# A change to a kernel

A Trainium2 kernel in raw Bass for eight cores. Each change is traced through the code before it is run; then its result is given, and at the end why.

## The inputs

The reference program's inputs, by name, type and shape, before any split over the cores:

~~~text
dense_ctx: float32 [1024, 16]
ids: int32 [1024, 32]
tbl_0: float32 [12500, 64]
tbl_1: float32 [125000, 64]
tbl_2: float32 [1250, 64]
tbl_3: float32 [125000, 64]
tbl_4: float32 [125000, 64]
tbl_5: float32 [1000, 64]
tbl_6: float32 [1250, 64]
tbl_7: float32 [1000, 64]
tbl_8: float32 [1250, 64]
tbl_9: float32 [1250, 64]
tbl_10: float32 [12500, 64]
tbl_11: float32 [1000, 64]
tbl_12: float32 [1000, 64]
tbl_13: float32 [1000, 64]
tbl_14: float32 [12500, 64]
tbl_15: float32 [1250, 64]
tbl_16: float32 [12500, 64]
tbl_17: float32 [1250, 64]
tbl_18: float32 [1250, 64]
tbl_19: float32 [1250, 64]
tbl_20: float32 [1250, 64]
tbl_21: float32 [12500, 64]
tbl_22: float32 [12500, 64]
tbl_23: float32 [1000, 64]
tbl_24: float32 [1000, 64]
tbl_25: float32 [12500, 64]
tbl_26: float32 [1000, 64]
tbl_27: float32 [1000, 64]
tbl_28: float32 [1000, 64]
tbl_29: float32 [1250, 64]
tbl_30: float32 [1250, 64]
tbl_31: float32 [1000, 64]
W_top1: float32 [208, 512]
b_top1: float32 [512]
W_top2: float32 [512, 256]
b_top2: float32 [256]
W_top3: float32 [256, 1]
L0_rec_w0: float32 [128, 1024]
L0_rec_b0: float32 [128]
L0_rec_w1: float32 [128, 2048]
L0_rec_b1: float32 [128]
~~~

## The kernel

This version passes the check below. Lines that stand in the diff are not repeated here, as marked.

~~~python
from contextlib import ExitStack
import numpy as np
import concourse.bass as bass
from concourse import mybir
F32 = mybir.dt.float32
F32R = mybir.dt.float32r
I32 = mybir.dt.int32
ALU = mybir.AluOpType
ACT = mybir.ActivationFunctionType
AXIS = mybir.AxisListType
CORES = 8
P = 128
FIELDS = 32
DIM = 64
HID = 64
DIRECT = 64
OUT = HID + DIRECT
N = 512
SPT = N // DIM
HALF = FIELDS // 2
GATHERS = FIELDS * SPT // P
X_ROWS = 2 * FIELDS
GROUPS = P // FIELDS
RIGHTS = FIELDS // GROUPS
UNIT = RIGHTS // 2
LEFTS = HID // FIELDS
PLAIN = (0, 0)
SPLIT = ((0, UNIT), (1, 0), (1, UNIT))
NSPLIT = len(SPLIT)
LEFT0_STEP = 4
X_SLOTS = 3
# ... lines 32 to 53 stand in the diff
    with ExitStack() as ctx:
        def sb(name, shape, dt=F32):
            return ctx.enter_context(nc.sbuf_tensor(name, shape, dt))
        def ps(name, shape):
            return ctx.enter_context(nc.psum_tensor(name, shape, F32))
        def sem(name):
            return ctx.enter_context(nc.semaphore(name))
        id_base = sb("id_base", [P, GATHERS * TILES + GATHERS], I32)
        table_rows = sb("table_rows", [P, GATHERS * TILES], I32)
        rows = sb("rows", [P, TILES, GATHERS, DIM])
        xrot = sb("xrot", [P, X_SLOTS, RIGHTS, N])
        xoth = sb("xoth", [P, OTHER_SLOTS, N])
# ... lines 66 to 71 stand in the diff
        zps = sb("zps", [P, STACK_SLOTS, N], F32R)
        zp = sb("zp", [P, UNIT, N])
        z = sb("z", [P, NSPLIT, UNIT, N])
        zh = sb("zh", [P, NSPLIT, UNIT, N], F32R)
        zl = sb("zl", [P, NSPLIT, UNIT, N], F32R)
        sum_low = sb("sum_low", [P, S])
        sum_high = sb("sum_high", [P, S])
        w0 = sb("w0", [P, KINDS, OUT])
        wp = sb("wp", [P, PAIR_TILES, OUT], F32R)
        w1p = sb("w1p", [P, UNIT, OUT])
        w1h = sb("w1h", [P, NSPLIT, UNIT, OUT], F32R)
        w1l = sb("w1l", [P, NSPLIT, UNIT, OUT], F32R)
        cols = sb("cols", [P, columns.shape[1]])
# ... lines 85 to 94 stand in the diff
        bias0 = cols[:, 0:1]
        bias1 = cols[:, 1:2]
        biasA = cols[:, 2:2 + M1]
        biasB = cols[:, 2 + M1:2 + M1 + M2]
        wC = cols[:, 2 + M1 + M2:2 + M1 + 2 * M2]
        y0 = ps("y0", [P, N])
        other = ps("other", [P, N])
        y1 = ps("y1", [P, 2, N])
        left = ps("left", [P, 2, LEFTS, N])
        topA = left[:, :, :, :].rearrange("p s l n -> p (s l) n")
        ids_in = sem("ids_in")
        rows_known = sem("rows_known")
        gathered = [sem(f"gathered{t}") for t in range(TILES)]
        x_written = [sem(f"x_written{t}") for t in range(TILES)]
        w0_in = sem("w0_in")
        cols_in = sem("cols_in")
# ... lines 111 to 121 stand in the diff
        other_ready = sem("other_ready")
        alone_in = [sem(f"alone_in{t}") for t in range(ALONE)]
        alone_made = sem("alone_made")
        set_in = sem("set_in")
        set_made = sem("set_made")
        set_high = sem("set_high")
        set_low = sem("set_low")
        stack_in = [sem(f"stack_in{s}") for s in range(STACK_SLOTS)]
        left_ready = [sem(f"left_ready{i}") for i in range(LEFTS)]
        z0_made = sem("z0_made")
        plain_made = sem("plain_made")
        z_made = [sem(f"z_made{i}") for i in range(NSPLIT)]
        z_high = [sem(f"z_high{i}") for i in range(NSPLIT)]
        z_low = [sem(f"z_low{i}") for i in range(NSPLIT)]
        l0_done = sem("l0_done")
        plain_done = sem("plain_done")
        high_done = [sem(f"high_done{i}") for i in range(NSPLIT)]
        low_done = [sem(f"low_done{i}") for i in range(NSPLIT)]
        direct_relu = sem("direct_relu")
        direct_summed = sem("direct_summed")
        last_relu = sem("last_relu")
        last_summed = sem("last_summed")
        hA_mm = sem("hA_mm")
        hA_ready = [sem(f"hA_ready{e}") for e in range(2)]
        hB_mm = sem("hB_mm")
        hB_ready = sem("hB_ready")
        y_mm = sem("y_mm")
        y_ready = sem("y_ready")
        y_out = sem("y_out")
        X_LOADS = GROUPS * 16
        OTHER_LOADS = GROUPS * 16
        STACK_LOADS = 3 * 16
        LEFT_PARTS = (2, 4)
        LAST = TILES - 1
        block = ctx.enter_context(nc.Block())
        def at_least(eng, s, value):
            if value > 0:
                eng.wait_ge(s, value)
        def view(ap, offset, dims):
            return bass.AP(ap.tensor, ap.offset + offset, [list(ap.ap[0])] + [list(d) for d in dims])
        def x_rows(t, row, dims):
# ... lines 163 to 168 stand in the diff
        def load_other(eng, t):
            for g in range(GROUPS):
                eng.dma_start(xoth[FIELDS * g:FIELDS * (g + 1), t % OTHER_SLOTS, :],
                              x_rows(t, LEFT0_STEP * g, [[N, FIELDS], [1, N]])).then_inc(other_in[t % OTHER_SLOTS], 16)
        @block.gpsimd
        def _(pool):
            pool.wait_ge(ids_in, 16)
            nc.gpsimd.tensor_tensor(
                table_rows[:].rearrange("p (t g) -> p t g", g=GATHERS),
                id_base[:, 0:GATHERS * TILES].rearrange("p (t g) -> p t g", g=GATHERS),
                view(id_base[:], GATHERS * TILES, [[0, TILES], [1, GATHERS]]),
                ALU.add).then_inc(rows_known, 1)
            pool.wait_ge(rows_known, 1)
            def gather(t, g):
                n = GATHERS * t + g
                pool.indirect_dma_start(
                    out=rows[:, t, g, :], out_offset=None, in_=table,
                    in_offset=bass.IndirectOffsetOnAxis(ap=table_rows[:, n:n + 1], axis=0),
                ).then_inc(gathered[t], 16)
            def low1(i, t):
                pool.wait_ge(z_high[i], t + 1)
                at_least(pool, low_done[i], t)
                nc.gpsimd.tensor_tensor(zl[:, i, :, :], z[:, i, :, :], zh[:, i, :, :].bitcast(F32),
                                        ALU.subtract).then_inc(z_low[i], 1)
            for t in range(EARLY_GATHERS):
                for g in range(GATHERS):
                    gather(t, g)
            for t in range(TILES):
                low1(0, t)
                if t + EARLY_GATHERS < TILES:
                    gather(t + EARLY_GATHERS, 0)
                if t < LAST:
                    low1(1, t)
                if t + EARLY_GATHERS < TILES:
                    gather(t + EARLY_GATHERS, 1)
                if t < LAST - 1:
                    low1(2, t)
        @block.sync
        def _(sp):
            sp.dma_start(id_base[:], ids).then_inc(ids_in, 16)
            def load_x(t, halves):
                s = t % X_SLOTS
                for h in halves:
                    for g in range(GROUPS):
                        src = x_rows(t, RIGHTS * g + UNIT * h, [[N, FIELDS], [1, UNIT * N]])
# ... lines 214 to 223 stand in the diff
                    both = [[N, HALF], [X_ROWS * N, PAIR_TILES], [1, N]]
                    sp.dma_start(xlow[g:g + PAIR_ROWS, :], x_rows(PAIR_TILES * n, 0, both)).then_inc(set_in, 16)
                    sp.dma_start(xhigh[g:g + PAIR_ROWS, :], x_rows(PAIR_TILES * n, HALF, both)).then_inc(set_in, 16)
            def stack_pair(n):
                k = next(k for k, s in enumerate(SETS) if n in s)
                g = PAIR_ROWS * SETS[k].index(n)
                s = n % STACK_SLOTS
                sp.wait_ge(set_high, k + 1)
                sp.wait_ge(set_low, k + 1)
                if n > SETS[0][0] + 1:
                    sp.wait_ge(l0_done, PAIR_TILES * (n - 1))
                for part, source in enumerate((zqh, zqh, zql)):
                    sp.dma_start(zps[PAIR_ROWS * part:PAIR_ROWS * (part + 1), s, :].bitcast(F32),
# ... lines 237 to 274 stand in the diff
                    sp.wait_ge(x_written[u], 32)
                    sp.wait_ge(other_ready, u - OTHER_SLOTS + 1)
                    load_other(sp, u)
                    sp.wait_ge(z_made[NSPLIT - 1], t + 1)
                    load_x(u, range(2))
                if t + 1 in SET_AT:
                    k = SET_AT.index(t + 1)
# ... lines 282 to 288 stand in the diff
                        sp.wait_ge(x_written[u], 32)
                    sp.dma_start(sum_low[DIRECT:LOW, :], dense).then_inc(top_in, 16)
                    sp.dma_start(wA[0:LOW, 0, :], W_top1[0:LOW, :]).then_inc(top_in, 16)
                    sp.dma_start(wA[:, 1, :], W_top1[LOW:LOW + OUT, :]).then_inc(top_in, 16)
                    sp.dma_start(wB, W_top2.rearrange("(m p) n -> p m n", p=P)).then_inc(top_in, 16)
            sp.wait_ge(y_ready, 1)
            sp.dma_start(out.rearrange("b a -> a b"), yrow[0:1, :]).then_inc(y_out, 16)
# ... lines 296 to 310 stand in the diff
                nc.scalar.activation(other[:], xoth[:, t % OTHER_SLOTS, :], ACT.Copy).then_inc(other_ready, 1)
            def hidden_out(t, i):
                act.wait_ge(l0_done, t + 1)
                at_least(act, z_made[0 if i == 0 else NSPLIT - 1], t - 1)
                pieces = ((0, 0, HID), (HID, 0, HID)) if i == 0 else tuple(
                    (FIELDS * g, FIELDS * (1 - g % 2), FIELDS) for g in range(GROUPS))
                for dst, h, n in pieces:
                    nc.scalar.activation(left[dst:dst + n, t % 2, i, :], y0[DIRECT + h:DIRECT + h + n, :], ACT.Relu,
                                         bias=bias0[DIRECT + h:DIRECT + h + n, :]).then_inc(left_ready[i], 1)
            def direct_out(t):
                act.wait_ge(l0_done, t + 1)
                nc.scalar.activation(y0[0:DIRECT, :], y0[0:DIRECT, :], ACT.Relu,
                                     bias=bias0[0:DIRECT, :]).then_inc(direct_relu, 1)
            def last_out(t):
                act.wait_ge(low_done[NSPLIT - 1], t + 1)
                nc.scalar.activation(y1[:, t % 2, :], y1[:, t % 2, :], ACT.Relu, bias=bias1).then_inc(last_relu, 1)
            def round1(i, t):
                act.wait_ge(z_made[i], t + 1)
                at_least(act, high_done[i], t)
                at_least(act, z_low[i], t)
                nc.scalar.activation(zh[:, i, :, :], z[:, i, :, :], ACT.Copy).then_inc(z_high[i], 1)
            def round_set(k):
# ... lines 333 to 367 stand in the diff
                nc.scalar.activation(hA[:, m, :], topA[:, m, 0:S], ACT.Relu,
                                     bias=biasA[:, m:m + 1]).then_inc(hA_ready[0], 1)
            for m in range(M2):
                act.wait_ge(hB_mm, m + 1)
                nc.scalar.activation(hB[:, m, :], (y0 if m else other)[:, 0:S], ACT.Relu,
                                     bias=biasB[:, m:m + 1]).then_inc(hB_ready, 1)
            act.wait_ge(y_mm, 1)
# ... lines 375 to 408 stand in the diff
                nc.vector.tensor_tensor(zq[mine, :], xlow[mine, :], xhigh[mine, :], ALU.mult).then_inc(set_made, 1)
            def low_set(k):
# ... lines 411 to 417 stand in the diff
                                        ALU.subtract).then_inc(set_low, 1)
            def operands(unit, t):
# ... lines 420 to 431 stand in the diff
                nc.vector.tensor_tensor(z[:, i, :, :], hidden, x, ALU.mult).then_inc(z_made[i], 1)
            def low1(i, t):
                dve.wait_ge(z_high[i], t + 1)
                at_least(dve, low_done[i], t)
                nc.vector.tensor_tensor(zl[:, i, :, :], z[:, i, :, :], zh[:, i, :, :].bitcast(F32),
                                        ALU.subtract).then_inc(z_low[i], 1)
            def sum_direct(t):
                dve.wait_ge(direct_relu, t + 1)
                nc.vector.reduce_sum(sum_low[0:DIRECT, t * SPT:(t + 1) * SPT],
                                     y0[0:DIRECT, :].rearrange("p (a d) -> p a d", d=DIM),
                                     axis=AXIS.X).then_inc(direct_summed, 1)
            def sum_last(t):
                dve.wait_ge(last_relu, t + 1)
# ... lines 445 to 461 stand in the diff
                if t in SET_AT:
                    products_set(SET_AT.index(t))
# ... lines 464 to 469 stand in the diff
            low1(1, LAST)
            low1(2, LAST)
            sum_last(LAST)
            for m in range(1, M1, 2):
                dve.wait_ge(hA_mm, m + 1)
                nc.vector.tensor_scalar(hA[:, m, :], topA[:, m, 0:S], biasA[:, m:m + 1], 0.0, op0=ALU.add,
                                        op1=ALU.max).then_inc(hA_ready[1], 1)
        @block.tensor
        def _(pe):
            def layer0(t):
                if t:
                    for i in range(LEFTS):
                        pe.wait_ge(left_ready[i], t * LEFT_PARTS[i])
                    pe.wait_ge(direct_summed, t)
                for j in range(UNIT):
                    pe.wait_ge(z0_made, 2 * t + j * 2 // UNIT + 1)
                    nc.tensor.matmul(y0[:], w0[:, j, :], z0[:, j, :], start=(j == 0), stop=False)
# ... lines 487 to 503 stand in the diff
                pe.wait_ge(z_high[i], t + 1)
                for j in range(UNIT):
                    for w in (w1h, w1l):
                        mm = nc.tensor.matmul(y1[:, t % 2, :], w[:, i, j, :], zh[:, i, j, :], start=False, stop=False)
                mm.then_inc(high_done[i], 1)
            def layer1_low(i, t):
                pe.wait_ge(z_low[i], t + 1)
                for j in range(UNIT):
# ... lines 512 to 535 stand in the diff
                    pe.wait_ge(top_in, 4 * 16)
                    pe.wait_ge(direct_summed, TILES)
                    pe.wait_ge(z_made[NSPLIT - 1], TILES)
                    for m in range(M1):
# ... lines 540 to 547 stand in the diff
            for m in range(M1):
                nc.tensor.matmul(topA[:, m, 0:S], wA[:, 1, m * P:(m + 1) * P], sum_high[:], start=False,
                                 stop=True).then_inc(hA_mm, 1)
            for a in range(M1):
                pe.wait_ge(hA_ready[a % 2], a // 2 + 1)
                for m in range(M2):
                    mm = nc.tensor.matmul((y0 if m else other)[:, 0:S], wB[:, a, m * P:(m + 1) * P], hA[:, a, :],
                                          start=(a == 0), stop=(a == M1 - 1))
                    if a == M1 - 1:
                        mm.then_inc(hB_mm, 1)
            for m in range(M2):
                pe.wait_ge(hB_ready, m + 1)
                mm = nc.tensor.matmul(y1[0:1, 0, 0:S], wC[:, m:m + 1], hB[:, m, :],
                                      start=(m == 0), stop=(m == M2 - 1))
            mm.then_inc(y_mm, 1)
def pair_fields():
    g, q = (a.reshape(P, 1) for a in np.unravel_index(np.arange(P), (GROUPS, FIELDS)))
    j = np.arange(UNIT).reshape(1, UNIT)
    left = np.broadcast_to((LEFT0_STEP * g + q) % FIELDS, (P, UNIT))
# ... lines 567 to 575 stand in the diff
    from concourse.bass_utils import run_bass_kernel_spmd
    a = {name: np.asarray(value) for name, value in inputs.items()}
    ids, dense = a["ids"], a["dense_ctx"]
    B = ids.shape[0]
    S = B // CORES
    TILES = S // SPT
    tables = [a[f"tbl_{f}"] for f in range(FIELDS)]
    table = np.concatenate(tables, axis=0)
    starts = np.cumsum([0] + [t.shape[0] for t in tables[:-1]]).astype(np.int32)
    base = np.repeat(starts.reshape(GATHERS, HALF), SPT, axis=1).T
    def direct_first(w):
        return np.concatenate([w[HID:], w[:HID]], axis=0)
# ... lines 588 to 594 stand in the diff
    units = [w1[FIELDS * ((g + i) % LEFTS) + q, (RIGHTS * g + first + j + q) % FIELDS] for i, first in (PLAIN,) + SPLIT]
    w1_blocks = np.ascontiguousarray(np.stack(units, axis=1))
    W1 = a["W_top1"]
    W_top1 = np.concatenate([W1[:DIRECT], W1[DIRECT + OUT:], W1[DIRECT:DIRECT + OUT]], axis=0)
    W_top2 = np.ascontiguousarray(a["W_top2"])
    columns = np.concatenate([direct_first(a["L0_rec_b0"]).reshape(P, 1), a["L0_rec_b1"].reshape(P, 1),
                              a["b_top1"].reshape(-1, P).T, a["b_top2"].reshape(-1, P).T,
                              a["W_top3"].reshape(-1, P).T], axis=1)
    columns = np.ascontiguousarray(columns)
    maps = []
    for core in range(CORES):
# ... lines 606 to 619 stand in the diff
~~~

## The check

Each version is built for the chip and then run in the instruction-level simulator with its race detector on. The run must end, and the outputs must be finite and agree with the reference within bounds. A version can fail by a data race, a semaphore race, a deadlock, NaN or inf, wrong values, a read of memory that it has not written, or a refusal by the build. The simulator fills memory that was never written with NaN and refuses most reads of bytes that still belong to an earlier tile. The race detector takes semaphore waits and drains, with what follows from them, as order. Queue order serves between TensorE's matmuls and transposes, except in the row-tile case below; on another engine it does not order a compute instruction's write after an earlier compute instruction's read, whatever the distance. It also counts as data races, when nothing orders them, two engines on one PSUM bank and 32-partition quadrant, reads included; two matmuls from different row tiles of one tiling mode into one bank and quadrant; and two Pool instructions in which different Q7 cores both read or both write the same 16 partitions, the cores being counted from each operand's start partition. A wait on an engine's compute instruction covers its earlier compute instructions. Most reads of SBUF or PSUM bytes last written under another tensor's name are refused, padding included.

## Change 1, to the kernel above

~~~diff
--- before.py
+++ after.py
@@ -32,22 +32,25 @@
 OTHER_SLOTS = 2
 STACK_SLOTS = 2
 PAIR_TILES = 2
-ALONE = PAIR_TILES
-SETS = ((1, 2, 3), (4, 5), (6, 7))
-SET_AT = (0, 5, 9)
+ALONE = 2 * PAIR_TILES
+SETS = ((2, 3, 4), (5, 6, 7))
+SET_AT = (2, 8)
 PAIR_ROWS = HALF * PAIR_TILES
 STACK = 3 * PAIR_ROWS
 EARLY_GATHERS = 10
 EARLY_WRITES = 8
-WARM_BEFORE, WARM_BETWEEN = 7, 14
-def build(nc, ids, table, w0_pairs, w1_blocks, W_top1, W_top2, columns, dense, out):
+KIND_ALONE = UNIT
+KIND_STACK = UNIT + 1
+FIRST_KINDS = UNIT + 1
+KINDS = FIRST_KINDS + PAIR_TILES
+WARM_BEFORE, WARM_BETWEEN = 7, 2
+def build(nc, ids, table, w0_pairs, w0_stacks, w1_blocks, W_top1, W_top2, columns, dense, out):
     S = dense.shape[1]
     DENSE = dense.shape[0]
     TILES = S // SPT
     H1, H2 = W_top1.shape[1], W_top2.shape[1]
     M1, M2 = H1 // P, H2 // P
     LOW = DIRECT + DENSE
-    KINDS = UNIT + PAIR_TILES + 1
     assert FIELDS * 2 == HID == DIM and HALF * SPT == P and TILES % PAIR_TILES == 0
     assert M1 == 2 * LEFTS and M2 == 2 and LOW <= P and TILES > EARLY_GATHERS > EARLY_WRITES
     x_dram = nc.dram_tensor("x_rows", (TILES, X_ROWS, N), F32, kind="Internal").ap()
@@ -66,6 +69,7 @@
         xlow = sb("xlow", [P, N])
         xhigh = sb("xhigh", [P, N])
         z0 = sb("z0", [P, UNIT, N])
+        za = sb("za", [P, N])
         zq = sb("zq", [P, N])
         zqh = sb("zqh", [P, N], F32R)
         zql = sb("zql", [P, N], F32R)
@@ -85,10 +89,10 @@
         hA = sb("hA", [P, M1, S])
         hB = sb("hB", [P, M2, S])
         yrow = sb("yrow", [1, S])
-        flat = z[:, :, :, :].rearrange("p i j n -> p (i j n)")
-        PAIRS = KINDS * OUT
-        w0_ab = flat[:, 0:2 * PAIRS].rearrange("p (e k o) -> p e k o", e=2, k=KINDS)
-        w1s = flat[:, 2 * PAIRS:2 * PAIRS + NSPLIT * UNIT * OUT].rearrange("p (i j o) -> p i j o", i=NSPLIT, j=UNIT)
+        flat = z[:, :, :, :].rearrange("p i j n -> p i (j n)")
+        w0_ab = flat[:, 1, 0:2 * FIRST_KINDS * OUT].rearrange("p (e k o) -> p e k o", e=2, k=FIRST_KINDS)
+        w1s = flat[:, 2, 0:NSPLIT * UNIT * OUT].rearrange("p (i j o) -> p i j o", i=NSPLIT, j=UNIT)
+        w0_st = hA[:, :, :].rearrange("p m s -> p (m s)").rearrange("p (e k o) -> p e k o", e=2, k=PAIR_TILES)
         flat_rows = rows[:, :, :, :].rearrange("p t g d -> p (t g d)")
         wA = flat_rows[:, 0:2 * H1].rearrange("p (k n) -> p k n", k=2)
         wB = flat_rows[:, 2 * H1:2 * H1 + M1 * H2].rearrange("p (m n) -> p m n", m=M1)
@@ -111,11 +115,14 @@
         w1_in = sem("w1_in")
         w1p_in = sem("w1p_in")
         top_in = sem("top_in")
+        w0_stack_in = sem("w0_stack_in")
         w0_folded = sem("w0_folded")
+        stack_folded = sem("stack_folded")
         wp_high = sem("wp_high")
         wp_low = sem("wp_low")
         w1_high = sem("w1_high")
         w1_low = sem("w1_low")
+        x_start_in = [sem(f"x_start_in{h}") for h in range(2)]
         x_first_in = [sem(f"x_first_in{s}") for s in range(X_SLOTS)]
         x_second_in = [sem(f"x_second_in{s}") for s in range(X_SLOTS)]
         other_in = [sem(f"other_in{s}") for s in range(OTHER_SLOTS)]
@@ -163,6 +170,15 @@
             return bass.AP(x_dram.tensor, x_dram.offset + (t * X_ROWS + row) * N, [list(d) for d in dims])
         def set_pairs_before(k):
             return sum(len(s) for s in SETS[:k])
+        def first_loads(t):
+            return (t // X_SLOTS + (1 if t % X_SLOTS else 0)) * X_LOADS
+        def second_loads(t):
+            return (t // X_SLOTS + 1) * X_LOADS
+        def load_alone(eng, t):
+            g = FIELDS * t
+            for part, row in ((xlow, 0), (xhigh, HALF)):
+                eng.dma_start(part[g:g + FIELDS, :],
+                              x_rows(t, row, [[N, FIELDS], [1, N]])).then_inc(alone_in[t], 16)
         def write_x(eng, t, copy):
             dst = x_rows(t, copy * FIELDS, [[DIM, P], [HALF * N, GATHERS], [1, DIM]])
             eng.dma_start(dst, rows[:, t, :, :]).then_inc(x_written[t], 16)
@@ -214,10 +230,12 @@
                         sp.dma_start(
                             xrot[FIELDS * g:FIELDS * (g + 1), s, UNIT * h:UNIT * (h + 1), :].rearrange("p j n -> p (j n)"),
                             src).then_inc((x_second_in if h else x_first_in)[s], 16)
-            def load_alone(t):
-                g = FIELDS * t
-                sp.dma_start(xlow[g:g + HALF, :], x_rows(t, 0, [[N, HALF], [1, N]])).then_inc(alone_in[t], 16)
-                sp.dma_start(xhigh[g:g + HALF, :], x_rows(t, HALF, [[N, HALF], [1, N]])).then_inc(alone_in[t], 16)
+            def load_start(h):
+                n = UNIT // 2
+                for g in range(GROUPS):
+                    src = x_rows(0, RIGHTS * g + n * h, [[N, FIELDS], [1, n * N]])
+                    sp.dma_start(xrot[FIELDS * g:FIELDS * (g + 1), 0, n * h:n * (h + 1), :].rearrange("p j n -> p (j n)"),
+                                 src).then_inc(x_start_in[h], 16)
             def load_set(k):
                 for m, n in enumerate(SETS[k]):
                     g = PAIR_ROWS * m
@@ -237,38 +255,39 @@
                                  source[g:g + PAIR_ROWS, :].bitcast(F32)).then_inc(stack_in[s], 16)
             sp.wait_ge(gathered[0], 16 * GATHERS)
             write_x(sp, 0, 0)
+            write_x(sp, 0, 1)
             sp.wait_ge(x_written[0], 32)
-            load_x(0, [0])
-            load_alone(0)
-            sp.wait_ge(gathered[1], 16 * GATHERS)
-            write_x(sp, 1, 0)
-            write_x(sp, 1, 1)
+            load_start(0)
+            load_start(1)
             load_x(0, [1])
             sp.wait_ge(x_written[1], 32)
             load_other(sp, 1)
+            load_alone(sp, 1)
             load_x(1, [0])
-            load_alone(1)
-            load_x(1, [1])
-            for t in range(2, EARLY_WRITES):
+            for t in range(2, 4):
                 sp.wait_ge(gathered[t], 16 * GATHERS)
                 for copy in range(2):
                     write_x(sp, t, copy)
-                if t == 3:
-                    sp.wait_ge(x_written[2], 32)
-                    sp.wait_ge(other_ready, 1)
-                    load_other(sp, 2)
-                    load_x(2, range(2))
-            for t in range(3, EARLY_WRITES):
-                sp.wait_ge(x_written[t], 32)
-            sp.wait_ge(alone_made, ALONE)
-            load_set(0)
+            load_x(1, [1])
+            sp.wait_ge(x_written[2], 32)
+            sp.wait_ge(other_ready, 1)
+            load_other(sp, 2)
+            load_alone(sp, 2)
+            load_x(2, [0])
+            sp.wait_ge(x_written[3], 32)
+            load_alone(sp, 3)
+            load_x(2, [1])
+            for t in range(4, EARLY_WRITES):
+                sp.wait_ge(gathered[t], 16 * GATHERS)
+                for copy in range(2):
+                    write_x(sp, t, copy)
             for t in range(TILES):
                 if t + EARLY_WRITES < TILES:
                     sp.wait_ge(gathered[t + EARLY_WRITES], 16 * GATHERS)
                     for copy in range(2):
                         write_x(sp, t + EARLY_WRITES, copy)
                 n = t // PAIR_TILES + 1
-                if t % PAIR_TILES == 0 and PAIR_TILES * n < TILES:
+                if t % PAIR_TILES == 0 and ALONE <= PAIR_TILES * n < TILES:
                     stack_pair(n)
                 if t + X_SLOTS < TILES:
                     u = t + X_SLOTS
@@ -282,7 +301,10 @@
                     for n in SETS[k]:
                         for u in range(PAIR_TILES * n, PAIR_TILES * (n + 1)):
                             sp.wait_ge(x_written[u], 32)
-                    sp.wait_ge(set_made, k)
+                    if k:
+                        sp.wait_ge(set_made, k)
+                    else:
+                        sp.wait_ge(alone_made, ALONE)
                     load_set(k)
                 if t == TILES - X_SLOTS:
                     for u in range(TILES):
@@ -296,15 +318,6 @@
             sp.wait_ge(y_out, 16)
         @block.scalar
         def _(act):
-            act.wait_ge(ids_in, 16)
-            act.dma_start(w0_ab, w0_pairs).then_inc(w0_in, 16)
-            act.dma_start(w1s, w1_blocks[:, 1:, :, :]).then_inc(w1_in, 16)
-            act.dma_start(cols[:], columns).then_inc(cols_in, 16)
-            act.dma_start(w1p[:], w1_blocks[:, 0, :, :]).then_inc(w1p_in, 16)
-            act.wait_ge(gathered[0], 16 * GATHERS)
-            write_x(act, 0, 1)
-            act.wait_ge(x_written[0], 32)
-            load_other(act, 0)
             def place_other(t):
                 act.wait_ge(other_in[t % OTHER_SLOTS], (t // OTHER_SLOTS + 1) * OTHER_LOADS)
                 at_least(act, z0_made, 2 * t)
@@ -333,35 +346,52 @@
                 act.wait_ge(set_made, k + 1)
                 if k:
                     for s in range(STACK_SLOTS):
-                        used = [n for n in range(SETS[k][0]) if n % STACK_SLOTS == s and n]
+                        used = [n for n in range(SETS[0][0], SETS[k][0]) if n % STACK_SLOTS == s]
                         act.wait_ge(stack_in[s], len(used) * STACK_LOADS)
                 rows_of = slice(0, PAIR_ROWS * len(SETS[k]))
                 nc.scalar.activation(zqh[rows_of, :], zq[rows_of, :], ACT.Copy).then_inc(set_high, 1)
-            act.wait_ge(w0_folded, 2)
-            nc.scalar.activation(wp[0:STACK, :, :], w0[0:STACK, UNIT:UNIT + PAIR_TILES, :], ACT.Copy).then_inc(wp_high, 1)
+            act.wait_ge(ids_in, 16)
+            act.dma_start(w0_ab, w0_pairs).then_inc(w0_in, 16)
+            nc.scalar.activation(hB[:, 0, 0:1], id_base[:, 0:1].bitcast(F32), ACT.Copy)
+            act.wait_ge(gathered[0], 16 * GATHERS)
+            act.dma_start(w1p[:], w1_blocks[:, 0, :, :]).then_inc(w1p_in, 16)
+            act.dma_start(cols[:], columns).then_inc(cols_in, 16)
+            act.dma_start(w1s, w1_blocks[:, 1:, :, :]).then_inc(w1_in, 16)
+            act.wait_ge(x_written[0], 32)
+            load_other(act, 0)
+            load_alone(act, 0)
+            place_other(0)
+            act.wait_ge(gathered[1], 16 * GATHERS)
+            for copy in range(2):
+                write_x(act, 1, copy)
+            act.dma_start(w0_st, w0_stacks).then_inc(w0_stack_in, 16)
             act.wait_ge(w1_in, 16)
             nc.scalar.activation(w1h[:], w1s, ACT.Copy).then_inc(w1_high, 1)
             act.wait_ge(cols_in, 16)
-            place_other(0)
-            place_other(1)
             hidden_out(0, 0)
             hidden_out(0, 1)
             direct_out(0)
+            act.wait_ge(stack_folded, 1)
+            nc.scalar.activation(wp[0:STACK, :, :], w0[0:STACK, KIND_STACK:KINDS, :], ACT.Copy).then_inc(wp_high, 1)
             for t in range(TILES):
                 round1(0, t)
                 if t:
                     last_out(t - 1)
-                if t + 2 < TILES:
-                    place_other(t + 2)
                 if t in SET_AT:
                     round_set(SET_AT.index(t))
                 round1(1, t)
-                if t + 1 < TILES:
+                if t == 0:
+                    place_other(1)
+                elif t + 1 < TILES:
                     hidden_out(t + 1, 0)
                 round1(2, t)
                 if t + 1 < TILES:
+                    if t == 0:
+                        hidden_out(t + 1, 0)
                     hidden_out(t + 1, 1)
                     direct_out(t + 1)
+                if t + 2 < TILES:
+                    place_other(t + 2)
             last_out(LAST)
             for m in range(0, M1, 2):
                 act.wait_ge(hA_mm, m + 1)
@@ -375,34 +405,31 @@
             nc.scalar.activation(yrow[0:1, :], y1[0:1, 0, 0:S], ACT.Copy).then_inc(y_ready, 1)
         @block.vector
         def _(dve):
-            dve.wait_ge(w0_in, 16)
-            nc.vector.tensor_tensor(w0[:], w0_ab[:, 0, :, :], w0_ab[:, 1, :, :], ALU.add).then_inc(w0_folded, 1)
-            dve.wait_ge(w0_folded, 1)
-            nc.vector.tensor_copy(w0[0:FIELDS, 0, :], w0_ab[0:FIELDS, 0, 0, :]).then_inc(w0_folded, 1)
-            dve.wait_ge(wp_high, 1)
-            mine = slice(PAIR_ROWS, 2 * PAIR_ROWS)
-            nc.vector.tensor_tensor(wp[mine, :, :], w0[mine, UNIT:UNIT + PAIR_TILES, :], wp[mine, :, :].bitcast(F32),
-                                    ALU.subtract).then_inc(wp_low, 1)
-            dve.wait_ge(w1_high, 1)
-            nc.vector.tensor_tensor(w1l[:], w1s, w1h[:].bitcast(F32), ALU.subtract).then_inc(w1_low, 1)
+            def low_stack():
+                dve.wait_ge(wp_high, 1)
+                mine = slice(PAIR_ROWS, 2 * PAIR_ROWS)
+                nc.vector.tensor_tensor(wp[mine, :, :], w0[mine, KIND_STACK:KINDS, :], wp[mine, :, :].bitcast(F32),
+                                        ALU.subtract).then_inc(wp_low, 1)
             def products0(t, halves=range(2)):
                 s = t % X_SLOTS
-                dve.wait_ge(x_first_in[s], (t // X_SLOTS + 1) * X_LOADS)
+                if t:
+                    dve.wait_ge(x_first_in[s], first_loads(t))
+                else:
+                    dve.wait_ge(x_start_in[halves[0]], X_LOADS)
                 dve.wait_ge(other_ready, t + 1)
                 at_least(dve, l0_done, t)
                 n = UNIT // 2 * len(halves)
                 mine = slice(halves[0] * UNIT // 2, halves[0] * UNIT // 2 + n)
                 nc.vector.tensor_tensor(z0[:, mine, :], view(other[:], 0, [[0, n], [1, N]]),
                                         xrot[:, s, mine, :], ALU.mult).then_inc(z0_made, len(halves))
-            def products_alone(t):
-                dve.wait_ge(alone_in[t], 32)
-                mine = slice(FIELDS * t, FIELDS * t + HALF)
-                nc.vector.tensor_tensor(zq[mine, :], xlow[mine, :], xhigh[mine, :], ALU.mult).then_inc(alone_made, 1)
+            def products_alone(tiles):
+                for t in tiles:
+                    dve.wait_ge(alone_in[t], 32)
+                mine = slice(FIELDS * tiles[0], FIELDS * (tiles[-1] + 1))
+                nc.vector.tensor_tensor(za[mine, :], xlow[mine, :], xhigh[mine, :], ALU.mult).then_inc(alone_made, len(tiles))
             def products_set(k):
                 dve.wait_ge(set_in, 32 * set_pairs_before(k + 1))
-                if k == 0:
-                    dve.wait_ge(l0_done, ALONE)
-                else:
+                if k:
                     dve.wait_ge(set_high, k)
                     dve.wait_ge(set_low, k)
                 mine = slice(0, PAIR_ROWS * len(SETS[k]))
@@ -411,7 +438,7 @@
                 dve.wait_ge(set_high, k + 1)
                 if k:
                     for s in range(STACK_SLOTS):
-                        used = [n for n in range(SETS[k][0]) if n % STACK_SLOTS == s and n]
+                        used = [n for n in range(SETS[0][0], SETS[k][0]) if n % STACK_SLOTS == s]
                         dve.wait_ge(stack_in[s], len(used) * STACK_LOADS)
                 mine = slice(0, PAIR_ROWS * len(SETS[k]))
                 nc.vector.tensor_tensor(zql[mine, :], zq[mine, :], zqh[mine, :].bitcast(F32),
@@ -420,12 +447,22 @@
                 i, first = unit
                 s = t % X_SLOTS
                 dve.wait_ge(left_ready[i], (t + 1) * LEFT_PARTS[i])
-                dve.wait_ge((x_second_in if first else x_first_in)[s], (t // X_SLOTS + 1) * X_LOADS)
+                if first:
+                    dve.wait_ge(x_second_in[s], second_loads(t))
+                elif t:
+                    dve.wait_ge(x_first_in[s], first_loads(t))
+                else:
+                    for h in range(2):
+                        dve.wait_ge(x_start_in[h], X_LOADS)
                 return view(left[:, t % 2, i, :], 0, [[0, UNIT], [1, N]]), xrot[:, s, first:first + UNIT, :]
-            def products_plain(t):
+            def products_plain(t, halves):
+                n = UNIT // halves
                 hidden, x = operands(PLAIN, t)
                 at_least(dve, plain_done, t)
-                nc.vector.tensor_tensor(zp[:], hidden, x, ALU.mult).then_inc(plain_made, 1)
+                for h in range(halves):
+                    mine = slice(n * h, n * (h + 1))
+                    nc.vector.tensor_tensor(zp[:, mine, :], hidden[:, mine, :], x[:, mine, :],
+                                            ALU.mult).then_inc(plain_made, 2 // halves)
             def products1(i, t):
                 hidden, x = operands(SPLIT[i], t)
                 at_least(dve, z_low[i], t)
@@ -445,17 +482,30 @@
                 nc.vector.reduce_sum(sum_high[:, t * SPT:(t + 1) * SPT],
                                      y1[:, t % 2, :].rearrange("p (a d) -> p a d", d=DIM),
                                      axis=AXIS.X).then_inc(last_summed, 1)
+            dve.wait_ge(w0_in, 16)
+            nc.vector.tensor_tensor(w0[:, 0:FIRST_KINDS, :], w0_ab[:, 0, :, :], w0_ab[:, 1, :, :], ALU.add).then_inc(w0_folded, 1)
+            dve.wait_ge(w0_folded, 1)
+            nc.vector.tensor_copy(w0[0:FIELDS, 0, :], w0_ab[0:FIELDS, 0, 0, :]).then_inc(w0_folded, 1)
             for half in range(2):
                 products0(0, [half])
-            for t in range(ALONE):
-                products_alone(t)
+            products_alone([0])
+            dve.wait_ge(w1_high, 1)
+            nc.vector.tensor_tensor(w1l[:], w1s, w1h[:].bitcast(F32), ALU.subtract).then_inc(w1_low, 1)
+            dve.wait_ge(w0_stack_in, 16)
+            nc.vector.tensor_tensor(w0[:, KIND_STACK:KINDS, :], w0_st[:, 0, :, :], w0_st[:, 1, :, :],
+                                    ALU.add).then_inc(stack_folded, 1)
             dve.wait_ge(w1_low, 1)
             for t in range(TILES):
-                products_plain(t)
+                products_plain(t, 1 if t else 2)
                 products1(0, t)
                 sum_direct(t)
-                if t + 1 < TILES:
-                    products0(t + 1)
+                if t == 0:
+                    low_stack()
+                else:
+                    if t == 1:
+                        products_alone([2, 3])
+                    if t + 1 < TILES:
+                        products0(t + 1)
                 if t == LAST:
                     low1(2, t - 1)
                 products1(1, t)
@@ -464,6 +514,9 @@
                 if t and t < LAST:
                     sum_last(t - 1)
                 products1(2, t)
+                if t == 0:
+                    products_alone([1])
+                    products0(1)
                 if t in SET_AT:
                     low_set(SET_AT.index(t))
             sum_last(LAST - 1)
@@ -487,17 +540,17 @@
                 if t < ALONE:
                     pe.wait_ge(alone_made, t + 1)
                     mine = slice(FIELDS * t, FIELDS * t + HALF)
-                    mm = nc.tensor.matmul(y0[:], w0[mine, UNIT + PAIR_TILES, :], zq[mine, :], start=False, stop=True)
+                    mm = nc.tensor.matmul(y0[:], w0[mine, KIND_ALONE, :], za[mine, :], start=False, stop=True)
                 else:
                     n = t // PAIR_TILES
                     s = n % STACK_SLOTS
-                    pe.wait_ge(stack_in[s], len([m for m in range(1, n + 1) if m % STACK_SLOTS == s]) * STACK_LOADS)
+                    pe.wait_ge(stack_in[s], len([m for m in range(SETS[0][0], n + 1) if m % STACK_SLOTS == s]) * STACK_LOADS)
                     mm = nc.tensor.matmul(y0[:], wp[0:STACK, t % PAIR_TILES, :], zps[0:STACK, s, :], start=False, stop=True)
                 mm.then_inc(l0_done, 1)
             def layer1_plain(t):
                 at_least(pe, last_summed, t - 1)
-                pe.wait_ge(plain_made, t + 1)
                 for j in range(UNIT):
+                    pe.wait_ge(plain_made, 2 * t + j * 2 // UNIT + 1)
                     mm = nc.tensor.matmul(y1[:, t % 2, :], w1p[:, j, :], zp[:, j, :], start=(j == 0), stop=False)
                 mm.then_inc(plain_done, 1)
             def layer1_high(i, t):
@@ -512,24 +565,27 @@
                     mm = nc.tensor.matmul(y1[:, t % 2, :], w1h[:, i, j, :], zl[:, i, j, :], start=False,
                                           stop=(i == NSPLIT - 1 and j == UNIT - 1))
                 mm.then_inc(low_done[i], 1)
-            def keep_warm(n):
+            def keep_warm(n, w):
                 for _ in range(n):
-                    nc.tensor.matmul(y1[:, 1, :], w1h[:, 0, 0, :], w1h[:, 0, :, :].rearrange("p k o -> p (k o)"),
+                    nc.tensor.matmul(y1[:, 1, :], w[:, 0, :], w[:, 0:UNIT, :].rearrange("p k o -> p (k o)"),
                                      start=True, stop=True)
-            pe.wait_ge(w1_high, 1)
+            pe.wait_ge(w0_in, 16)
+            keep_warm(WARM_BEFORE, w0_ab[:, 0, :, :])
             pe.wait_ge(w0_folded, 2)
-            pe.wait_ge(x_first_in[0], X_LOADS)
-            keep_warm(WARM_BEFORE)
             layer0(0)
-            keep_warm(WARM_BETWEEN)
+            keep_warm(WARM_BETWEEN, w0)
             pe.wait_ge(w1p_in, 16)
             pe.wait_ge(w1_low, 1)
-            pe.wait_ge(wp_low, 1)
             for t in range(TILES):
                 layer1_plain(t)
                 if t:
                     layer1_low(2, t - 1)
                 layer1_high(0, t)
+                if t == 0:
+                    layer1_high(1, t)
+                    layer1_high(2, t)
+                if t == ALONE - 1:
+                    pe.wait_ge(wp_low, 1)
                 if t + 1 < TILES:
                     layer0(t + 1)
                 if t == LAST:
@@ -540,8 +596,9 @@
                         nc.tensor.matmul(topA[:, m, 0:S], wA[0:LOW, 0, m * P:(m + 1) * P], sum_low[0:LOW, :],
                                          start=True, stop=False)
                 layer1_low(0, t)
-                layer1_high(1, t)
-                layer1_high(2, t)
+                if t:
+                    layer1_high(1, t)
+                    layer1_high(2, t)
                 layer1_low(1, t)
             layer1_low(2, LAST)
             pe.wait_ge(last_summed, TILES)
@@ -567,9 +624,9 @@
     right = (RIGHTS * g + j + q) % FIELDS
     r, tile = (a.reshape(P, 1) for a in np.unravel_index(np.arange(P) % PAIR_ROWS, (HALF, PAIR_TILES)))
     mine = (tile == np.arange(PAIR_TILES).reshape(1, PAIR_TILES)) & (np.arange(P).reshape(P, 1) < STACK)
-    alone = (q < HALF) & (g < ALONE)
-    left = np.concatenate([left, np.where(mine, r, FIELDS), np.where(alone, q, FIELDS)], axis=1)
-    right = np.concatenate([right, np.where(mine, r + HALF, FIELDS), np.where(alone, q + HALF, FIELDS)], axis=1)
+    alone = q < HALF
+    left = np.concatenate([left, np.where(alone, q, FIELDS), np.where(mine, r, FIELDS)], axis=1)
+    right = np.concatenate([right, np.where(alone, q + HALF, FIELDS), np.where(mine, r + HALF, FIELDS)], axis=1)
     return left, right
 def kernel(**inputs):
     import concourse.bacc as bacc
@@ -588,7 +645,9 @@
     w0 = direct_first(a["L0_rec_w0"]).reshape(OUT, FIELDS, FIELDS)
     w0 = np.pad(w0, ((0, 0), (0, 1), (0, 1))).transpose(1, 2, 0)
     left, right = pair_fields()
-    w0_pairs = np.ascontiguousarray(np.stack([w0[left, right], w0[right, left]], axis=1))
+    both = np.stack([w0[left, right], w0[right, left]], axis=1)
+    w0_pairs = np.ascontiguousarray(both[:, :, :FIRST_KINDS])
+    w0_stacks = np.ascontiguousarray(both[:, :, FIRST_KINDS:])
     w1 = a["L0_rec_w1"].reshape(OUT, HID, FIELDS).transpose(1, 2, 0)
     g, q = (v.reshape(P, 1) for v in np.unravel_index(np.arange(P), (GROUPS, FIELDS)))
     j = np.arange(UNIT).reshape(1, UNIT)
@@ -606,14 +665,14 @@
         mine = slice(core * S, (core + 1) * S)
         by_row = ids[mine].reshape(TILES, SPT, GATHERS, HALF).transpose(3, 1, 0, 2).reshape(P, TILES * GATHERS)
         maps.append({"in_ids": np.ascontiguousarray(np.concatenate([by_row, base], axis=1)),
-                     "in_table": table, "in_w0": w0_pairs, "in_w1": w1_blocks, "in_W_top1": W_top1,
+                     "in_table": table, "in_w0": w0_pairs, "in_w0_stacks": w0_stacks, "in_w1": w1_blocks, "in_W_top1": W_top1,
                      "in_W_top2": W_top2, "in_columns": columns,
                      "in_dense": np.ascontiguousarray(dense[mine].T)})
     nc = bacc.Bacc("TRN2", target_bir_lowering=False)
     aps = {name: nc.dram_tensor(name, v.shape, mybir.dt.from_np(v.dtype), kind="ExternalInput").ap()
            for name, v in maps[0].items()}
     out = nc.dram_tensor("out_y", (S, 1), F32, kind="ExternalOutput").ap()
-    build(nc, aps["in_ids"], aps["in_table"], aps["in_w0"], aps["in_w1"], aps["in_W_top1"], aps["in_W_top2"],
+    build(nc, aps["in_ids"], aps["in_table"], aps["in_w0"], aps["in_w0_stacks"], aps["in_w1"], aps["in_W_top1"], aps["in_W_top2"],
           aps["in_columns"], aps["in_dense"], out)
     r = run_bass_kernel_spmd(nc, maps, core_ids=list(range(CORES)))
     return np.concatenate([r.results[core]["out_y"] for core in range(CORES)], axis=0)
~~~

### Trace

1. The diff in order.
 - Constants: `ALONE` 2→4, `SETS` to pairs 2–4 and 5–7, `SET_AT` to (2, 8), new kind indices.
 - Buffers: new `za`; `w0_ab` moves to `z[:,1]`, `w1s` to `z[:,2]`, new `w0_st` in `hA`.
 - Semaphores: `w0_stack_in`, `stack_folded`, `x_start_in`; helpers `first_loads`, `second_loads`, `load_alone`.
 - SP: start-up loads reordered; `load_start` replaces `load_x(0,[0])`; `load_set(0)` moves into the loop at t=1.
 - ACT: set-up reordered, a one-column copy into `hB`, `place_other` moved.
 - DVE: stack weights folded separately, `products_alone(tiles)`, plain products in two halves at t=0, reordered loop.
 - PE: warm-up operands, alone matmul from `za`, `plain_made` counted by 2, `layer1_high` earlier at t=0.
 - Host: kinds reordered, `in_w0_stacks` added.

2. Shapes. GROUPS=4, RIGHTS=8, UNIT=4, FIRST_KINDS=5, KINDS=7, OUT=128. `SETS` reaches pair 7, so TILES=16 and S=128. `w0_ab` needs 2·5·128=1280 of 2048 floats; `w1s` needs 3·4·128=1536 of 2048. `w0_st` needs 512, and `hA` is M1·S=4·128=512, so o=128 matches `w0_stacks`. The host concatenates 4+1+2 kinds and slices at 5, matching `KIND_ALONE`=4 and `KIND_STACK`=5. `za` adds 2 KiB; the sum is about 188 KiB against about 208, so space closes.

3. Do weights staged in `z` get overwritten early? `products1(1,0)` writes `z[:,1]`. Its readers are the fold, the `tensor_copy` and `keep_warm(WARM_BEFORE, w0_ab[...])`. It waits `left_ready`, which follows `l0_done` 1, and PE reached that after the warm-up and `w0_folded` 2. `products1(2,0)` writes `z[:,2]`; ACT's read is covered by `w1_high`, DVE's own by `dve.wait_ge(w1_low, 1)`. Both are ordered by semaphores. `hA` is rewritten only after the tail's matmuls, far behind `stack_folded`.

4. x slots. `load_start(h)` fills `xrot[:,0,2h:2h+2]` from rows 8g+2h, and `products0(0,[h])` waits `x_start_in[h]` at 64. Slot 0's `x_first_in` gets no load for t=0: `first_loads(3)`=64, `first_loads(6)`=128, `first_loads(1)`=64, `first_loads(4)`=128. `second_loads(0)`=64, `second_loads(3)`=128. All agree with the increments. `load_x(3)` waits `z_made[2]` ≥ 1, which covers DVE's earlier reads of slot 0.

5. Alone tiles. `load_alone` writes 32 rows at 32t after `x_written[t]` ≥ 32: ACT waits it for tile 0, SP for 1, 2 and 3. Rows 16..47 exist in the doubled x. DVE multiplies [0:32], [32:64] and [64:128], every row loaded. `alone_made` goes 1, 2, 4; PE waits t+1. `load_set(0)` waits `alone_made` 4 before overwriting `xlow`. Because products land in `za`, `products_set(0)` no longer needs `l0_done`: nothing earlier used `zq`.

6. Is the alone matmul legal for t=2 and 3? It takes `w0[mine, KIND_ALONE, :]` and `za[mine, :]` at partitions 64:80 and 96:112, K=16. The Trainium skill's TensorE page admits operand start partitions 0/32/64/96 for 32-row tiles. Start 96 is new for a printed matmul, and no printed line shows a builder restriction. Different row tiles write `y0`, but layer0(t+1) waits `left_ready` and `direct_summed`, which depend on `l0_done`, so they never meet.

7. First trip for deadlock. ACT: loads for tile 0, `place_other(0)`, `write_x(1)`, the stack DMA, `w1h`, then `l0_done` 1. PE needs `w0_folded` 2, `z0_made` 2 and `alone_made` 1; DVE makes these before it waits `w1_high`. ACT issues `w1h` before `hidden_out(0,0)`, and DVE folds the stack before plain(0), so `stack_folded` arrives. In t=0 DVE runs plain, z0, `sum_direct`, `low_stack` (needs `wp_high`, which ACT makes before `round1(0,0)`), z1, z2, alone 1, `products0(1)`. The last needs `other_ready` 2, from `place_other(1)` after `round1(1,0)`. ACT then reaches `hidden_out(1,0)` after `round1(2,0)`. PE does high 0, 1, 2, then layer0(1) with `z0_made` 4 and `alone_made` 2. No cycle.

8. Trip t=1. DVE makes alone 2 and 3, then `products0(2)`, needing `other_ready` 3 from `place_other(2)` at the end of ACT's t=0, whose wait is `z0_made` 4. PE's layer0(2) gets `alone_made` 4. SP in t=0 loads `other` 3 after `other_ready` 2; in t=1 it waits `other_ready` 3 and `z_made[2]` 2, then tiles 4..9 in `x_written` (9 written in t=1) and loads set 0. All precede DVE's `products_set(0)`.

9. Trip t=2. `products_set(0)` waits `set_in` 96, three pairs of 32. `stack_pair(2)` on SP waits `set_high` 1 and `set_low` 1, made by ACT and DVE within t=2. ACT's `last_out(1)` before it needs `low_done[2]` 2, which PE issues after plain(2), gated by `last_summed` 1 from DVE's t=1. SP stalled here holds back only tile 5's loads, first used by `products0(5)` in t=4. PE's layer0(4) at t=3 waits `stack_in[0]` 48: count of m in {2}.

10. Second set. SP at t=7 has written tile 15 and waits `set_made` 1. `products_set(1)` waits `set_in` 192 and `set_high`, `set_low` 1. `used` gives pairs 2 and 4 on slot 0 and 3 on slot 1, so 96 and 48. `stack_pair(4)` waits `l0_done` 6, the end of tiles 4 and 5 in that slot. Pair 5 waits for set 1, so no later increment can meet those waits.

11. PSUM. Warm matmuls write `y1[:,1]`; the first other-engine access is `last_out(1)`, after PE's later instructions. They read `w0_ab` after `w0_in` and `w0[:,0:4]` after `w0_folded` 2; the later write of `w0[:,5:7]` is disjoint. `place_other` writes `other` only after `z0_made` 2t, clear of DVE's reads. `left` alternates banks, with `z_made` guarding reuse.

12. Remaining places. ACT reads `id_base` after `ids_in`; small positive integers as fp32 give no NaN, and that `hB` column is rewritten in the tail before use. `plain_made` gains 2 per tile (1+1, or 2), and PE waits 2t+1 and 2t+2. `zp` reuse waits `plain_done`. `wp_low`, which follows `wp_high`, is waited at t=3 before the first stacked matmul. The moved fold waits all have counterparts.

13. Every count and reuse traced closes. The riskiest new access is the K=16 matmul at partition 96; the skill's 0/32/64/96 rule closes it as far as the lines show, with a builder refusal the residual risk. The forecast is a pass.

Verdict before the run: it passes the check (chance of passing: 69 in 100).

### Result

The version passed the check. It also gave the right result on a Trainium2 chip.

## Why change 1 passed

A near version failed with a semaphore race:

~~~text
SemaphoreRace: Activation (I-661) waits for semaphore $102 gathered0 >= 16, which can be met by Pool (I-57) (incremented it to 16) and also by Pool (I-60) (incremented it to 32): on hardware the wait may pass after either.
~~~

From that version to this one:

~~~diff
--- before.py
+++ after.py
@@ -353,11 +353,9 @@
             act.wait_ge(ids_in, 16)
             act.dma_start(w0_ab, w0_pairs).then_inc(w0_in, 16)
-            act.wait_ge(gathered[0], 16)
+            nc.scalar.activation(hB[:, 0, 0:1], id_base[:, 0:1].bitcast(F32), ACT.Copy)
+            act.wait_ge(gathered[0], 16 * GATHERS)
             act.dma_start(w1p[:], w1_blocks[:, 0, :, :]).then_inc(w1p_in, 16)
             act.dma_start(cols[:], columns).then_inc(cols_in, 16)
-            act.wait_ge(gathered[0], 16 * GATHERS)
             act.dma_start(w1s, w1_blocks[:, 1:, :, :]).then_inc(w1_in, 16)
-            act.wait_ge(cols_in, 16)
-            nc.scalar.activation(hB[:, 0, 0:1], bias0, ACT.Copy)
             act.wait_ge(x_written[0], 32)
             load_other(act, 0)
@@ -370,4 +368,5 @@
             act.wait_ge(w1_in, 16)
             nc.scalar.activation(w1h[:], w1s, ACT.Copy).then_inc(w1_high, 1)
+            act.wait_ge(cols_in, 16)
             hidden_out(0, 0)
             hidden_out(0, 1)
~~~

The wait that could most easily have broken is the ACT wait that paces its start-up DMAs. `GATHERS` is 2, and both `gather(0, 0)` and `gather(0, 1)` add 16 to `gathered[0]`, with nothing between them that orders one completion before the other.

The near version waited `act.wait_ge(gathered[0], 16)`. Its message says the increments by I-57 and I-60 can each meet that wait; they are these two gathers, since no other Pool instruction adds to `gathered[0]`. The Trainium skill's DMA page gives the mechanism: with two DMAs in flight on one semaphore, a partial count can come from either, and does not tell which bytes have landed.

The passing version waits `act.wait_ge(gathered[0], 16 * GATHERS)`, which is 32, the whole total of that semaphore. Both completions are needed, so only one state satisfies it. SP's wait before `write_x(sp, 0, 0)` uses the same full count.

In the near version only the `w1p` and `cols` DMAs stood between the partial wait and a full one, and neither reads `rows`, so its outputs were likely safe on a chip (not run). The table warm-up now reads `id_base` after `ids_in`, and `cols_in` is waited before `hidden_out(0, 0)`, the first printed use of `bias0`.

The trace in hindsight. One remark in step 9 is false: tile 5's loads are not first used by `products0(5)` in t=4, since ACT's `place_other(5)` at the end of its t=3 already waits for `load_other(sp, 5)`. It changes nothing, because `stack_pair(2)` needs only what ACT and DVE make within t=2. Steps 4, 5, 7, 8, 10 and the counts of step 9 carry the pass: the load counts, `alone_made` 1, 2, 4, the start-up order and the stack counts 96 and 48 all recount. The trace never tests the waits on `gathered[0]`, where the near version failed; step 10 asks whether a later increment can meet a wait, but only for `stack_in`. Step 2 infers 16 tiles from `SETS`. Step 6 left open whether the build takes operands starting at partition 96; the pass and the right result on the chip settle that for this kernel.

To carry over. When start-up DMAs are paced by a semaphore that several DMAs in flight increment, check that each wait asks for a total which only one set of completions can reach, here `16 * GATHERS` and not 16.
